# A change to a kernel

A Trainium2 kernel in raw Bass. Each change is traced through the code before it is run; then its result is given, and at the end why.

## The inputs

From the reference program:

~~~python
kernel_name = 'mk_vit_tower_d2_tok_img256_r4_5aeefe'
~~~

The reference program's inputs, by name, type and shape:

~~~text
x: float32 [128, 1, 84, 84]
L0_tok_weight: float32 [1600, 64]
L0_tok_bias: float32 [64]
L0_attn_Wq: float32 [64, 64]
L0_attn_Wk: float32 [64, 64]
L0_attn_Wv: float32 [64, 64]
L0_ffn_hl_w: float32 [4, 16, 64]
L0_ffn_hl_b: float32 [4, 16]
L0_ffn_wq: float32 [4, 4, 16, 16]
L0_ffn_wk: float32 [4, 16, 16]
L0_ffn_wv: float32 [4, 16, 16]
L0_ffn_gate_w: float32 [4, 4, 64]
L0_ffn_gate_b: float32 [4, 4]
L0_ffn_ln_g: float32 [16]
L0_ffn_ln_b: float32 [16]
L0_ffn_fc1_w: float32 [16, 16]
L0_ffn_fc1_b: float32 [16]
L0_ffn_fc2_w: float32 [16, 16]
L0_ffn_fc2_b: float32 [16]
L0_ffn_fnorm_g: float32 [16]
L0_ffn_fnorm_b: float32 [16]
L0_ffn_fgate_w: float32 [4, 64]
L1_attn_Wq: float32 [64, 64]
L1_attn_bq: float32 [64]
L1_attn_Wk: float32 [64, 64]
L1_attn_bk: float32 [64]
L1_attn_Wv: float32 [64, 64]
L1_attn_bv: float32 [64]
L1_attn_Wo: float32 [64, 64]
L1_attn_bo: float32 [64]
L1_ffn_W1: float32 [64, 256]
L1_ffn_b1: float32 [256]
L1_ffn_Wg: float32 [256, 8]
L1_ffn_bg: float32 [8]
L1_ffn_Wd: float32 [8, 256, 64]
L1_ffn_bd: float32 [8, 64]
~~~

## The kernel

This version passes the check below. Parts that the changes do not touch are left out, as marked.

~~~python
import concourse.bass as bass
from concourse import mybir
from contextlib import ExitStack
B, S, D = 128, 5, 64
PH, PW, SW = 64, 25, 12
PAIRS = (SW * (S - 1) + PW + 1) // 2
STEPS = SW // 2
NH, DH, NE = 4, 16, 4
NC = NE * NH
HID, E = 256, 8
KC = HID // 128
EPS, EPS_FFN = 1e-5, 1e-8
S0 = 3
S1 = S - S0
WARM_GATES = 42
WN = E * D + E
VW = 2 * D + NH
FW = VW + NE * NC
HALF = E // 2 * D
WA_N = E + HALF
ACT_TOKENS, DVE_TOKENS = (0, 2), (1, 3)
XCHUNKS = [(7, 9), (9, 12), (12, 18), (18, 24), (24, 30), (30, PAIRS), (0, 4), (4, 7)]
W_LAST = 2 * 2 * D
W_AT = [W_LAST + D, 0, 2 * D] + [W_LAST + D + 2 * D * (j - 2) for j in range(3, STEPS)]
WSPLIT = W_LAST
def table(*entries):
    at, found = 0, {}
    for name, count in entries:
        found[name] = (at, count)
        at += count
    return found, at
TOKB, N_TOKB = table(("tok_b", S * D), ("ones", 128))
WA, N_WA = table(("q", D), ("k", D), ("v", D), ("centre", D))
WB, N_WB = table(("hl_t", D + 1), ("hl", D), ("centre", D), ("mean", NH), ("bd_vt", D), ("bd_g", NE * NC), ("bd_q", NE * D),
                 ("bd_k", D), ("fc1", D), ("fc2", D), ("ln_g", 1), ("ln_b", 1), ("fn_g", 1), ("fn_b", 1),
                 ("fg_block", NH * NH), ("fg_t", NH))
WC, N_WC = table(("q", D), ("k", D), ("bk", 1), ("bq", 1), ("v", D), ("bv", 1), ("o_t", D), ("bo", D),
                 ("ones", 128), ("w1", HID))
ROWS, N_ROWS = table(("gate_b", NC), ("bg", E), ("first", E), ("ln_g", D), ("ln_b", D),
                     ("fn_g", D), ("fn_b", D))
def vit_tower_kernel(nc: bass.Bass, x: bass.AP, w_tok: bass.AP, tokb: bass.AP, ident_in: bass.AP, wa: bass.AP,
# ... lines 42 to 44 left out
    ALU = mybir.AluOpType
    ACT = mybir.ActivationFunctionType
    X = mybir.AxisListType.X
    ctx = ExitStack()
    with ctx:
        def sb(name, shape, dt=fp32):
            return ctx.enter_context(nc.sbuf_tensor(name, shape, dt))
        def sem(name):
            return ctx.enter_context(nc.semaphore(name))
# ... lines 54 to 59 left out
        wc_sb = sb("wc_sb", [D + 1, N_WC])
        rows_sb = sb("rows_sb", [128, N_ROWS])
        onehot_sb = sb("onehot_sb", [NH, NH, 128])
        bd_sb = sb("bd_sb", [S * E, S * D])
        gate_rows_sb = sb("gate_rows_sb", [128, NE, NE * D])
        wd_sb = sb("wd_sb", [128, KC, WN])
        a0_t1 = sb("a0_t1", [D, D])
        a0_u = sb("a0_u", [D, D])
# ... lines 68 to 145 left out
        fg = sb("fg", [B, S, NH])
        fgm = sb("fgm", [B, S])
        fge = sb("fge", [B, S, NH])
        fgr = sb("fgr", [B, S])
        gT = sb("gT", [128, KC, S, B])
        mlm = sb("mlm", [B, S])
        ml = sb("ml", [B, S, E])
        me = sb("me", [B, S, E])
        mt2 = sb("mt2", [B, S, E])
        msel = sb("msel", [B, S, E])
        mcm = sb("mcm", [B, S])
        mr = sb("mr", [B, S])
        mt = sb("mt", [B, S, E])
        wsel = sb("wsel", [B, S, E])
        wselT = sb("wselT", [S * E, B])
        yprod = sb("yprod", [B, S, E + 1, D])
        fin = sb("fin", [B, S, D])
        c_eps = sb("c_eps", [128, 1])
        c_epsf = sb("c_epsf", [128, 1])
        psum = ctx.enter_context(nc.psum_tensor("psum", [128, 8, 512], fp32))
        bank = [psum[:, i, :] for i in range(8)]
        def part(tile, tab, name, n=None):
            a, c = tab[name]
            return tile[0:n, a:a + c] if n else tile[:, a:a + c]
        wt_in = [sem("wt_in0"), sem("wt_in1")]
        x_in = [sem(f"x_in{m}") for m in range(len(XCHUNKS))]
        tokb_in = sem("tokb_in")
        ident_in_s = sem("ident_in_s")
        wa_in = sem("wa_in")
        wb_in = sem("wb_in")
        wc_in = sem("wc_in")
# ... lines 177 to 226 left out
        g_ready = sem("g_ready")
        gate_b_ready = sem("gate_b_ready")
        iszero_ready = sem("iszero_ready")
        sxc_mm = sem("sxc_mm")
        sxc_ready = sem("sxc_ready")
        yc_ready = sem("yc_ready")
        f1_ready = sem("f1_ready")
        gained = sem("gained")
        fo_ready = sem("fo_ready")
        fc1_ready = sem("fc1_ready")
        hT_ready = sem("hT_ready")
        fc2_ready = sem("fc2_ready")
        fgl_mm = sem("fgl_mm")
        w1_ready = sem("w1_ready")
        gT_ready = sem("gT_ready")
        mlog_ready = sem("mlog_ready")
        y_dve = sem("y_dve")
        y_act = sem("y_act")
        y_last = sem("y_last")
        yprod_act = sem("yprod_act")
        wsel_ready = sem("wsel_ready")
        wsel_turned = sem("wsel_turned")
        wselT_ready = sem("wselT_ready")
        base_ready = sem("base_ready")
        base_in = sem("base_in")
        fin_ready = sem("fin_ready")
        out_done = [sem("out_done0"), sem("out_done1")]
        dve_step = sem("dve_step")
        act_step = sem("act_step")
        pool_step = sem("pool_step")
        fix_step = sem("fix_step")
        block = ctx.enter_context(nc.Block())
        def over(ap, n, at):
            shape = list(ap.shape)
            return ap.unsqueeze(at).broadcast_to(shape[:at] + [n] + shape[at:])
        LO, HI = slice(0, S0), slice(S0, S)
        def gate_products(engine, s):
            n = (s + 1) * NE
            return engine.tensor_tensor(gprod[s][:, 0:n, :].rearrange("b k (f h) -> b k f h", h=NH),
                                        gt[:, 0:s + 1, :].rearrange("b t (e f h) -> b (t e) f h", e=NE, h=NH),
                                        over(fp[:, s, 0:s + 1, :].rearrange("b t (e h) -> b (t e) h", h=NH), NE, 2),
                                        ALU.mult)
        def mixed_products(engine, t):
            return engine.tensor_tensor(mixp[:, t, t:S, :].rearrange("b s (n d) -> b s n d", n=NH),
                                        over(sxv[:, t, D:2 * D].rearrange("b (n d) -> b n d", n=NH), S - t, 1),
                                        over(pc[:, t:S, t, :], DH, 3), ALU.mult)
        @block.sync
        def _(sp):
            def load_x(m):
                a, b = XCHUNKS[m]
                sp.dma_start(x_sb[:, a:b, :], x[:, a:b, :]).then_inc(x_in[m], 16)
            sp.dma_start(wt_sb[:, 0:WSPLIT], w_tok[:, 0:WSPLIT]).then_inc(wt_in[0], 16)
            load_x(0)
            sp.dma_start(wt_sb[:, WSPLIT:], w_tok[:, WSPLIT:]).then_inc(wt_in[1], 16)
            load_x(1)
            load_x(2)
            sp.dma_start(wa_sb[:, :], wa).then_inc(wa_in, 16)
            for m in range(3, len(XCHUNKS)):
                load_x(m)
            sp.dma_start(ident[:, :], ident_in).then_inc(ident_in_s, 16)
            sp.dma_start(wb_sb[:, :], wb).then_inc(wb_in, 16)
            sp.dma_start(wc_sb[:, :], wc).then_inc(wc_in, 16)
            sp.dma_start(rows_sb[:, :], rows).then_inc(rows_in, 16)
            sp.dma_start(onehot_sb[:, :, :], onehot).then_inc(onehot_in, 16)
            sp.dma_start(gate_rows_sb[:, :, :], gate_rows).then_inc(gate_rows_in, 16)
            sp.dma_start(bd_sb[:, :], bd).then_inc(bd_in, 16)
            sp.dma_start(wd_sb[:, :, :], wd).then_inc(wd_in, 16)
            for i, (a, b) in enumerate(((0, S - 1), (S - 1, S))):
                sp.wait_ge(fin_ready, i + 1)
                sp.dma_start(out[:, a:b, :], fin[:, a:b, :]).then_inc(out_done[i], 16)
            for i in range(2):
                sp.wait_ge(out_done[i], 16)
        @block.gpsimd
        def _(pool):
            G = nc.gpsimd
            MUL = ALU.mult
            pool.dma_start(tokb_sb[:, :], tokb).then_inc(tokb_in, 16)
            def attention(k, src):
                pool.wait_ge(h_ready, 2 * k - 1)
                pool.wait_ge(q_hi_ready, k)
                for s in range(S1):
                    last = G.tensor_tensor(prod[:, S0 + s, :, :], over(q_hi[:, s, :], S, 1), src[:, :, :], MUL)
                last.then_inc(sprod_hi, 1)
                if k == 2:
                    G.tensor_tensor(hb[:, :, :], h[:, :, :], over(a1_c[:, 1:1 + D], S, 1), ALU.add).then_inc(hb_ready, 1)
                pool.wait_ge(v_ready, k)
                pool.wait_ge(p_ready, k)
                for s in range(S0, S):
                    last = G.tensor_tensor(pvp[:, s, :, :], v_sb[:, :, :], over(p[:, s, :], D, 2), MUL)
                last.then_inc(pvp_hi, 1)
            attention(1, h)
            pool.wait_ge(rows_in, 16)
            for s in range(S):
                last = G.tensor_copy(gprod[s][:, (s + 1) * NE, :], part(rows_sb, ROWS, "gate_b"))
            last.then_inc(gate_b_ready, 1)
            pool.wait_ge(sxv_act, 2)
            pool.wait_ge(sxv_dve, 1)
            for i, s in enumerate((4, 3)):
                n = s + 1
                pool.wait_ge(fq_ready, i + 1)
                G.tensor_tensor(fprod[s][:, :, :].rearrange("b t (e c) -> b t e c", e=NE),
                                over(fq_hi[:, s - S0, :].rearrange("b (e c) -> b e c", e=NE), n, 1),
                                over(sxv[:, 0:n, 0:D], NE, 2), MUL).then_inc(fprod_ready, 1)
            G.tensor_scalar(iszero[:, :, :], sxv[:, :, 0:D], 0.0, None, ALU.is_equal).then_inc(iszero_ready, 1)
            pool.wait_ge(g_ready, 1)
            pool.wait_ge(fp_ready, 1)
            gate_products(G, 4).then_inc(gprod_ready, 1)
            pool.wait_ge(pc_ready, 1)
            for t in (2, 3, 4):
                mixed_products(G, t).then_inc(mixp_pool, 1)
            pool.wait_ge(gained, 1)
            pool.wait_ge(rstd_ready, 4)
            G.tensor_tensor(xh[:, :, :], f1g[:, :, :].rearrange("b s (n d) -> b (s n) d", n=NH),
                            over(rs[:, :], DH, 2), MUL).then_inc(pool_step, 1)
            pool.wait_ge(pool_step, 1)
            G.tensor_tensor(fo[:, :, :], xh[:, :, :].rearrange("b (s n) d -> b s (n d)", n=NH),
                            over(part(rows_sb, ROWS, "fn_b"), S, 1), ALU.add).then_inc(fo_ready, 1)
            attention(2, h)
        @block.tensor
        def _(pe):
            def mm(o, lhsT, rhs, start=True, stop=True, **k):
                return nc.tensor.matmul(o, lhsT, rhs, start=start, stop=stop, **k)
            def keep_warm(n, spare=7):
                for _ in range(n):
                    mm(bank[spare][:, :], idle[:, :], idle[:, 0:1].broadcast_to([128, 512]))
            def turn(k, src, wait_lo, n_lo, wait_hi, n_hi, hi_first=False):
                for lo in ((False, True) if hi_first else (True, False)):
                    pe.wait_ge(*((wait_lo, n_lo) if lo else (wait_hi, n_hi)))
                    for s in range(S)[LO if lo else HI]:
                        o = bank[1][0:D, s * B:(s + 1) * B] if lo else bank[2][0:D, (s - S0) * B:(s - S0 + 1) * B]
                        last = nc.tensor.transpose(o, src[:, s, :], ident[:, :])
                    last.then_inc(turned_lo if lo else turned_hi, 1)
            def attention(k, w, extra):
                n = 2 * D + extra
                pe.wait_ge(aT_hi, [0, 1, 5][k])
                for s in range(S0, S):
                    last = mm(bank[4][:, (s - S0) * n:(s - S0 + 1) * n], aT[0:D, s, :], w[:, 0:n])
                last.then_inc(qv_hi_mm, 1)
                pe.wait_ge(aT_lo, [0, 1, 5][k])
                for s in range(S0):
                    last = mm(bank[3][:, s * n:(s + 1) * n], aT[0:D, s, :], w[:, 0:n])
                last.then_inc(qv_lo_mm, 1)
            def attended_hi(k, residual):
                hi = bank[2][:, 0:S1 * D]
                mm(hi, ident[:, :], residual[:, HI, :], stop=False)
                pe.wait_ge(pvp_hi, k)
                for t in range(S):
                    last = mm(hi, ident[:, :], pvp[:, HI, t, :], start=False, stop=(t == S - 1))
                last.then_inc(h_hi_mm, 1)
            pe.wait_ge(idle_ready, 1)
# ... lines 377 to 380 left out
            order = [q for a, b in XCHUNKS for q in range(a, b)]
            chunk = {a: m for m, (a, _) in enumerate(XCHUNKS)}
            for i, q in enumerate(order):
                m, j = divmod(q, STEPS)
                if q in chunk:
# ... lines 386 to 499 left out
            for rows, bk in ((LO, 5), (HI, 6)):
                mm(bank[bk][:, 0:(rows.stop - rows.start) * D], ident[:, :], f1[:, rows, :], stop=False,
                   skip_group_check=True)
            for i, (rows, bk) in enumerate(((LO, 5), (HI, 6))):
                pe.wait_ge(hT_ready, i + 1)
                for j, s in enumerate(range(S)[rows]):
                    last = mm(bank[bk][:, j * D:(j + 1) * D], hT[:, s, :], fc2, start=False, skip_group_check=True)
                last.then_inc(fc2_ready, 1)
            keep_warm(4)
# ... lines 509 to 526 left out
            pe.wait_ge(h_hi, 2)
            mm(bank[7][:, 0:S * D], ident[:, :], h[:, :, :], stop=False)
            keep_warm(9, spare=0)
            turn(6, xa, xa_lo, 3, xa_hi, 3)
            keep_warm(1, spare=0)
            w1 = WC["w1"][0]
            pe.wait_ge(aT_lo, 6)
            for c in range(KC):
                mm(bank[3 + c][:, 0:S0 * B], wc_sb[:, w1 + c * 128:w1 + (c + 1) * 128], aT[:, LO, :]).then_inc(w1_ready, 1)
            pe.wait_ge(aT_hi, 6)
            for c in range(KC):
                mm(bank[5 + c][:, 0:S1 * B], wc_sb[:, w1 + c * 128:w1 + (c + 1) * 128], aT[:, HI, :]).then_inc(w1_ready, 1)
            pe.wait_ge(wd_in, 16)
            def output(o, s, a, b, start=True):
                for c in range(KC):
                    last = mm(o, gT[:, c, s, :], wd_sb[:, c, a:b], start=(start and c == 0), stop=(c == KC - 1),
                              skip_group_check=not start)
                return last
            for s in range(S):
                if s in (0, S0):
                    pe.wait_ge(gT_ready, 2 if s == 0 else 4)
                last = output(bank[1 + s][:, 0:WA_N], s, 0, WA_N)
            last.then_inc(mlog_ready, 1)
            for i, s in enumerate(DVE_TOKENS):
                last = output(bank[6][:, i * HALF:(i + 1) * HALF], s, WA_N, WN)
            last.then_inc(y_dve, 1)
            pe.wait_ge(wsel_ready, 1)
            turned_w = bank[1 + ACT_TOKENS[-1]][0:S * E, WA_N:WA_N + B]
            nc.tensor.transpose(turned_w, wsel[:, :, :].rearrange("b s e -> b (s e)"), ident[:, :]).then_inc(wsel_turned, 1)
            output(bank[0][:, 0:HALF], ACT_TOKENS[0], WA_N, WN)
            pe.wait_ge(wselT_ready, 1)
            pe.wait_ge(bd_in, 16)
            mm(bank[7][:, 0:S * D], wselT[:, :], bd_sb[:, :], start=False).then_inc(base_ready, 1)
            output(bank[0][:, HALF:2 * HALF], ACT_TOKENS[1], WA_N, WN).then_inc(y_act, 1)
            output(bank[S][:, WA_N:WA_N + 3 * D], S - 1, WA_N, WN - D)
            pe.wait_ge(base_in, 1)
            output(bank[7][:, S * D:(S + 1) * D], S - 1, WN - D, WN).then_inc(y_last, 1)
        @block.scalar
        def _(act):
            A = nc.scalar
            steps = [0]
            def inverse_std(k, out_, tmp, var, scale, eps):
                act.wait_ge(var_ready, k)
                A.activation(tmp, var, ACT.Ln, bias=eps[:, :], scale=scale).then_inc(act_step, 1)
                steps[0] += 1
                act.wait_ge(act_step, steps[0])
                A.activation(out_, tmp, ACT.Exp, scale=-0.5).then_inc(rstd_ready, 1)
            def evacuate(lo, k, g=None, b=None):
                act.wait_ge(turned_lo if lo else turned_hi, k)
                n = S0 if lo else S1
                src = bank[1 if lo else 2][0:D, 0:n * B].rearrange("d (s b) -> d s b", b=B)
                dst = aT[0:D, LO if lo else HI, :]
                if g is None:
                    A.copy(dst, src).then_inc(aT_lo if lo else aT_hi, 1)
                else:
                    A.activation(dst, src, ACT.Identity, scale=g, bias=b).then_inc(aT_lo if lo else aT_hi, 1)
            def exponent(k, out_, in_, scale=1.0):
                act.wait_ge(sc_ready, k)
                A.activation(out_, in_, ACT.Exp, scale=scale).then_inc(exp_ready, 1)
            def attention(k, k_var, extra):
                evacuate(False, [0, 1, 5][k])
                evacuate(True, [0, 1, 5][k])
                n = 2 * D + extra
                hi = bank[4][:, 0:S1 * n].rearrange("b (s c) -> b s c", c=n)
                lo = bank[3][:, 0:S0 * n].rearrange("b (s c) -> b s c", c=n)
                act.wait_ge(qv_hi_mm, k)
                A.copy(q_hi[:, :, :], hi[:, :, 0:D]).then_inc(q_hi_ready, 1)
                if k == 1:
                    A.preload_act_table_set("natural_log_exp_and_others")
                inverse_std(k_var, rstd[:, :], lnv[:, :], ag[:, :, 1], 1.0, c_eps)
                act.wait_ge(rstd_ready, k_var)
                for s in range(S0, S):
                    A.activation(v_sb[:, s, :], hi[:, s - S0, D:2 * D], ACT.Copy, scale=rstd[:, s:s + 1])
                if extra:
                    A.copy(ab_sb[:, HI, :], hi[:, :, 2 * D:n])
                act.wait_ge(prod_lo, k)
                if extra:
                    A.copy(ab_sb[:, LO, :], lo[:, :, 2 * D:n]).then_inc(v_ab, 1)
                for s in range(S0):
                    last = A.activation(v_sb[:, s, :], lo[:, s, D:2 * D], ACT.Copy, scale=rstd[:, s:s + 1])
                last.then_inc(v_ready, 1)
            A.preload_act_table_set("gelu_and_others")
            act.wait_ge(prep_mm, 1)
            A.copy(a0_t1[:, :], bank[3][0:D, 0:D]).then_inc(prep_cp, 1)
            act.wait_ge(prep_mm, 2)
            A.copy(a0_u[:, :], bank[3][0:D, 0:D]).then_inc(prep_cp, 1)
            act.wait_ge(prep_mm, 3)
            A.copy(a0_w[:, :], bank[3][0:D, 0:2 * D]).then_inc(prep_cp, 1)
            act.wait_ge(tok_done, 1)
            A.activation(h[:, :, :], bank[0][:, 0:S * D].rearrange("b (s d) -> b s d", d=D), ACT.Gelu).then_inc(h_ready, 1)
            act.wait_ge(prep_mm, 4)
            A.copy(f_r[:, :], bank[6][0:D, 0:FW - D + NE * D]).then_inc(prep_cp, 1)
            attention(1, 1, 0)
            act.wait_ge(prep_mm, 5)
            A.copy(wf[:, D:], bank[6][0:D + 1, 0:FW + NE * D])
            A.copy(wf[:, 0:D], part(wb_sb, WB, "hl")).then_inc(prep_cp, 1)
            act.wait_ge(prep_mm, 6)
            A.copy(a1_t1[:, :], bank[0][0:D, 0:D])
            A.copy(a1_y[:, :], bank[0][0:D, D:2 * D + 2])
            A.copy(a1_c[:, :], bank[0][:, 192:193 + D])
            A.copy(fgp[:, :, :, NH], over(bank[0][:, 300:300 + NH], S, 1)).then_inc(prep_cp, 1)
            exponent(1, p[:, :, :], sc[:, :, :])
            act.wait_ge(prep_mm, 7)
            A.copy(a1_w[:, D:], bank[0][0:D, D:2 * D + 2])
            A.copy(a1_u[:, :], bank[0][0:D, 0:D]).then_inc(prep_cp, 1)
            def take_hi(k):
                act.wait_ge(h_hi_mm, k)
                A.copy(h[:, HI, :], bank[2][:, 0:S1 * D].rearrange("b (s d) -> b s d", d=D)).then_inc(h_hi, 1)
            act.wait_ge(prep_mm, 8)
            A.copy(a1_w[:, 0:D], bank[0][0:D, 0:D])
            A.activation(fgw[:, :], part(wb_sb, WB, "fg_block", D), ACT.Copy,
                         scale=part(wb_sb, WB, "fn_g", D)).then_inc(prep_cp, 1)
            take_hi(1)
            inverse_std(2, rstd[:, :], lnv[:, :], ag[:, :, 1], 1.0, c_eps)
            evacuate(True, 2)
            act.wait_ge(sxv_mm, 2)
            sxv_b4 = bank[4][:, 0:2 * FW].rearrange("b (s c) -> b s c", c=FW)
            A.copy(sxv[:, 2:4, :], sxv_b4[:, :, 0:VW]).then_inc(sxv_act, 1)
            act.wait_ge(sxv_mm, 3)
            A.copy(sxv[:, 4, :], bank[5][:, 0:VW]).then_inc(sxv_act, 1)
            act.wait_ge(fq_mm, 1)
            A.copy(fq_hi[:, 1, :], bank[6][:, 0:NE * D]).then_inc(fq_ready, 1)
            A.copy(gt[:, 2:4, :], sxv_b4[:, :, VW:FW])
            A.copy(gt[:, 4, :], bank[5][:, VW:FW])
            act.wait_ge(fq_mm, 4)
            A.copy(fq_hi[:, 0, :], bank[1][:, 0:NE * D]).then_inc(fq_ready, 1)
            act.wait_ge(sxv_dve, 1)
            A.copy(gt[:, 0:2, :], bank[3][:, 0:2 * FW].rearrange("b (s c) -> b s c", c=FW)[:, :, VW:FW]
                   ).then_inc(g_ready, 1)
            act.wait_ge(sxc_mm, 1)
            A.copy(sxc[:, :, :], bank[7][0:NH, 0:S * D].rearrange("b (s d) -> b s d", s=S)).then_inc(sxc_ready, 1)
            act.wait_ge(resid_mm, 1)
            A.copy(resid[:, :, :], bank[5][:, 0:S * D].rearrange("b (s d) -> b s d", s=S)).then_inc(resid_ready, 1)
            exponent(2, fp[:, LO, 0:S0, :], fs[:, LO, 0:S0, :], scale=float(DH) ** 0.5)
            act.wait_ge(iszero_ready, 1)
            A.activation(iszero[:, :, :], iszero[:, :, :], ACT.Copy, accum_out=pads[:, :]).then_inc(pads_ready, 1)
            exponent(3, fp[:, HI, :, :], fs[:, HI, :, :], scale=float(DH) ** 0.5)
            exponent(4, gs[:, :, :], lb[:, :, :])
            act.wait_ge(y_mm, 1)
# ... lines 666 to 668 left out
            evacuate(True, 3, part(wb_sb, WB, "ln_g", D), part(wb_sb, WB, "ln_b", D))
            evacuate(False, 3, part(wb_sb, WB, "ln_g", D), part(wb_sb, WB, "ln_b", D))
            evacuate(True, 4)
            evacuate(False, 4)
            inverse_std(4, rs[:, :], ls[:, :], s2[:, :], 1.0 / DH, c_epsf)
            exponent(5, fge[:, :, :], fg[:, :, :])
            attention(2, 5, 2)
            exponent(6, p[:, :, :], sc[:, :, :], scale=float(D) ** -0.5)
            take_hi(2)
            inverse_std(6, rstd[:, :], lnv[:, :], ag[:, :, 1], 1.0, c_eps)
            act.wait_ge(rstd_ready, 6)
            A.preload_act_table_set("gelu_and_others")
            evacuate(True, 6)
            for c in range(KC):
                act.wait_ge(w1_ready, 1 + c)
                A.activation(gT[:, c, LO, :], bank[3 + c][:, 0:S0 * B].rearrange("p (s b) -> p s b", b=B),
                             ACT.Gelu).then_inc(gT_ready, 1)
            for c in range(KC):
                act.wait_ge(w1_ready, 3 + c)
                A.activation(gT[:, c, HI, :], bank[5 + c][:, 0:S1 * B].rearrange("p (s b) -> p s b", b=B),
                             ACT.Gelu).then_inc(gT_ready, 1)
            act.wait_ge(gT_ready, 4)
            A.preload_act_table_set("natural_log_exp_and_others")
            exponent(7, me[:, :, :], mt[:, :, :])
            act.wait_ge(wsel_ready, 1)
            def weigh(s, first, src):
                for e in range(E // 2):
                    last = A.activation(yprod[:, s, first + e, :], src[:, e * D:(e + 1) * D], ACT.Copy,
                                        scale=wsel[:, s, first + e:first + e + 1])
                return last
            act.wait_ge(wsel_turned, 1)
            A.copy(wselT[:, :], bank[1 + ACT_TOKENS[-1]][0:S * E, WA_N:WA_N + B]).then_inc(wselT_ready, 1)
            weigh(ACT_TOKENS[0], 0, bank[1 + ACT_TOKENS[0]][:, E:WA_N])
            act.wait_ge(base_ready, 1)
            A.copy(yprod[:, :, E, :], bank[7][:, 0:S * D].rearrange("b (s d) -> b s d", s=S)).then_inc(base_in, 1)
            weigh(ACT_TOKENS[1], 0, bank[1 + ACT_TOKENS[1]][:, E:WA_N])
            act.wait_ge(y_act, 1)
            for i, s in enumerate(ACT_TOKENS):
                weigh(s, E // 2, bank[0][:, i * HALF:(i + 1) * HALF]).then_inc(yprod_act, 1)
        @block.vector
        def _(dve):
            V = nc.vector
            MUL, ADD, SUB = ALU.mult, ALU.add, ALU.subtract
            steps = [0]
            def step(ins):
                steps[0] += 1
                ins.then_inc(dve_step, 1)
                return steps[0]
            def done(n):
                dve.wait_ge(dve_step, n)
            def link(ins):
                done(step(ins))
            V.memset(idle[:, :], 0.0).then_inc(idle_ready, 1)
            V.memset(aT[D:D + 1, :, :], 1.0)
# ... lines 723 to 725 left out
            V.memset(c_eps[:, :], EPS)
            link(V.memset(c_epsf[:, :], EPS_FFN))
            def statistics(k_var, k_hi=0):
                for s in range(S):
                    if k_hi and s == S0:
                        dve.wait_ge(h_hi, k_hi)
                    last = V.bn_stats(st[:, s, :], h[:, s, :])
                link(last)
                for s in range(S):
                    last = V.bn_aggr(ag[:, s, :], st[:, s, :])
                last.then_inc(var_ready, 1)
                dve.wait_ge(var_ready, k_var)
            def normalise(k_var, k_hi):
                statistics(k_var, k_hi)
                link(V.tensor_tensor(xc[:, :, :], h[:, :, :], over(ag[:, :, 0], D, 2), SUB))
                dve.wait_ge(rstd_ready, k_var)
                V.tensor_tensor(xa[:, LO, :], xc[:, LO, :], over(rstd[:, LO], D, 2), MUL).then_inc(xa_lo, 1)
                V.tensor_tensor(xa[:, HI, :], xc[:, HI, :], over(rstd[:, HI], D, 2), MUL).then_inc(xa_hi, 1)
            def evacuate_hi(k):
                dve.wait_ge(turned_hi, k)
                V.tensor_copy(aT[0:D, HI, :], bank[2][0:D, 0:S1 * B].rearrange("d (s b) -> d s b", b=B)
                              ).then_inc(aT_hi, 1)
            def attention(k, k_var, k_exp, residual):
                statistics(k_var)
                dve.wait_ge(qv_lo_mm, k)
                n = 2 * D if k == 1 else 2 * D + 2
                V.tensor_tensor(prod[:, LO, :, :],
                                over(bank[3][:, 0:S0 * n].rearrange("b (s c) -> b s c", c=n)[:, :, 0:D], S, 2),
                                over(h[:, :, :], S0, 1), MUL).then_inc(prod_lo, 1)
                dve.wait_ge(prod_lo, k)
                n_lo = step(V.tensor_reduce(sc[:, LO, :], prod[:, LO, :, :], X, ADD))
                dve.wait_ge(rstd_ready, k_var)
                n_rr = step(V.tensor_tensor(rr[:, :, :], over(rstd[:, :], S, 2), over(rstd[:, :], S, 1), MUL))
                if k == 2:
                    dve.wait_ge(v_ab, 1)
                    n = step(V.tensor_tensor(ab[:, :], ab_sb[:, :, 0], rstd[:, :], MUL))
                    n2 = step(V.tensor_tensor(ab2[:, :], ab_sb[:, :, 1], rstd[:, :], MUL))
                    done(n)
                    link(V.tensor_scalar(ab[:, :], ab[:, :], a1_c[:, 0:1], None, ADD))
                    n_rr = step(V.tensor_tensor(abst[:, :, :], over(ab[:, :], S, 2), over(ab2[:, :], S, 1), ADD))
                dve.wait_ge(sprod_hi, k)
                link(V.tensor_reduce(sc[:, HI, :], prod[:, HI, :, :], X, ADD))
                link(V.tensor_tensor(sc[:, :, :], sc[:, :, :], rr[:, :, :], MUL))
                if k == 2:
                    link(V.tensor_tensor(sc[:, :, :], sc[:, :, :], abst[:, :, :], ADD))
                link(V.tensor_reduce(mx[:, :], sc[:, :, :], X, ALU.max))
                V.tensor_tensor(sc[:, :, :], sc[:, :, :], over(mx[:, :], S, 2), SUB).then_inc(sc_ready, 1)
                dve.wait_ge(exp_ready, k_exp)
                link(V.tensor_reduce(sm[:, :], p[:, :, :], X, ADD))
                link(V.reciprocal(sm[:, :], sm[:, :]))
                scale = float(D) ** -0.5 if k == 1 else 1.0
                V.scalar_tensor_tensor(p[:, :, :], p[:, :, :], scale, over(sm[:, :], S, 2), MUL, MUL).then_inc(p_ready, 1)
                dve.wait_ge(p_ready, k)
                dve.wait_ge(v_ready, k)
                link(V.tensor_tensor(pvp[:, LO, :, :], over(v_sb[:, :, :], S0, 1), over(p[:, LO, :], D, 3), MUL))
                link(V.tensor_reduce(att[:, :, :], pvp[:, LO, :, :].rearrange("b s t d -> b s d t"), X, ADD))
                if k == 2:
                    dve.wait_ge(hb_ready, 1)
                return V.tensor_tensor(h[:, LO, :], residual[:, LO, :], att[:, :, :], ADD)
# ... lines 785 to 804 left out
            def score_sums(s):
                return V.tensor_reduce(fs[:, s, 0:s + 1, :].rearrange("b t c -> b (t c)"),
                                       fprod[s][:, :, :].rearrange("b t (c d) -> b (t c) d", d=DH), X, ADD)
            blocks = ((LO, S0), (HI, S))
            def by_key(t, g):
                return t[:, blocks[g][0], 0:blocks[g][1], :].rearrange("b s t c -> b s c t")
            def key_max(g):
                return V.tensor_reduce(fm[:, blocks[g][0], :], by_key(fs, g), X, ALU.max)
            def less_max(g):
                rows, n = blocks[g]
                V.tensor_tensor(fs[:, rows, 0:n, :], fs[:, rows, 0:n, :], over(fm[:, rows, :], n, 2), SUB
                                ).then_inc(sc_ready, 1)
            def key_sum(g):
                return V.tensor_reduce(fr[:, blocks[g][0], :], by_key(fp, g), X, ADD)
            def inverse(g):
                return V.reciprocal(fr[:, blocks[g][0], :], fr[:, blocks[g][0], :])
            def normal(g):
                rows, n = blocks[g]
                return V.tensor_tensor(fp[:, rows, 0:n, :], fp[:, rows, 0:n, :], over(fr[:, rows, :], n, 2), MUL)
            def gate_sums(s):
                return V.tensor_reduce(lg[:, s, :], gprod[s][:, :, :].rearrange("b k c -> b c k"), X, ADD)
# ... lines 826 to 875 left out
            def fix(ins):
                fixes[0] += 1
                ins.then_inc(fix_step, 1)
                dve.wait_ge(fix_step, fixes[0])
# ... lines 880 to 902 left out
            def by_gate(t):
                return t[:, :, :].rearrange("b s (e h) -> b s e h", h=NH)
# ... lines 905 to 951 left out
            link(V.tensor_tensor(f1g[:, :, :], xh_s, over(part(rows_sb, ROWS, "ln_g"), S, 1), MUL))
            V.tensor_tensor(f1[:, :, :], f1g[:, :, :], over(part(rows_sb, ROWS, "ln_b"), S, 1), ADD).then_inc(f1_ready, 1)
            dve.wait_ge(aT_lo, 3)
            n_m1T = [step(V.tensor_scalar(m1T[:, LO, :], aT[0:D, LO, :], 0.0, None, ALU.not_equal))]
            dve.wait_ge(f1_ready, 1)
            n_m1 = step(V.tensor_scalar(m1[:, :, :], f1[:, :, :], 0.0, None, ALU.not_equal))
            for i, (rows, bk) in enumerate(((LO, 3), (HI, 4))):
# ... lines 959 to 961 left out
                dve.wait_ge(fc1_ready, i + 1)
                done(n_m1T[i])
                n = rows.stop - rows.start
                V.scalar_tensor_tensor(hT[0:D, rows, :], bank[bk][0:D, 0:n * B].rearrange("d (s b) -> d s b", b=B),
                                       0.0, m1T[:, rows, :], ALU.max, MUL).then_inc(hT_ready, 1)
            n_y = []
            for i, (rows, bk) in enumerate(((LO, 5), (HI, 6))):
                dve.wait_ge(fc2_ready, i + 1)
                n = rows.stop - rows.start
                n_y.append(step(V.tensor_tensor(y_s[:, rows, :], bank[bk][:, 0:n * D].rearrange("b (s d) -> b s d", s=n),
                                                m1[:, rows, :], MUL)))
            n_s1, n_sq = [], []
            for i, g in enumerate(halves):
                done(n_y[i])
                n_s1.append(step(V.tensor_reduce(s1[:, g], y[:, g, :], X, ADD)))
            for i, g in enumerate(halves):
                done(n_s1[i])
                V.scalar_tensor_tensor(yc[:, g, :], over(s1[:, g], DH, 2), -1.0 / DH, y[:, g, :], MUL, ADD
                                       ).then_inc(yc_ready, 1)
            for i, g in enumerate(halves):
                dve.wait_ge(yc_ready, i + 1)
                n_sq.append(step(V.tensor_tensor(sq[:, g, :], yc[:, g, :], yc[:, g, :], MUL)))
            for i, g in enumerate(halves):
                done(n_sq[i])
                last = V.tensor_reduce(s2[:, g], sq[:, g, :], X, ADD)
            last.then_inc(var_ready, 1)
            V.tensor_tensor(f1g[:, :, :], yc[:, :, :].rearrange("b (s n) d -> b s (n d)", n=NH),
                            over(part(rows_sb, ROWS, "fn_g"), S, 1), MUL).then_inc(gained, 1)
            dve.wait_ge(rstd_ready, 4)
            dve.wait_ge(fgl_mm, 1)
            n_fgp = step(V.tensor_tensor(fgp[:, :, :, 0:NH],
                                         bank[0][:, 0:S * NC].rearrange("b (s f n) -> b s f n", s=S, f=NH),
                                         over(rs[:, :].rearrange("b (s n) -> b s n", n=NH), NH, 2), MUL))
            done(n_fgp)
            link(V.tensor_reduce(fg[:, :, :], fgp[:, :, :, :], X, ADD))
            link(V.tensor_reduce(fgm[:, :], fg[:, :, :], X, ALU.max))
            V.tensor_tensor(fg[:, :, :], fg[:, :, :], over(fgm[:, :], NH, 2), SUB).then_inc(sc_ready, 1)
            dve.wait_ge(exp_ready, 5)
            link(V.tensor_reduce(fgr[:, :], fge[:, :, :], X, ADD))
            link(V.reciprocal(fgr[:, :], fgr[:, :]))
            link(V.tensor_tensor(fge[:, :, :], fge[:, :, :], over(fgr[:, :], NH, 2), MUL))
            dve.wait_ge(fo_ready, 1)
            fo3 = fo[:, :, :].rearrange("b s (n d) -> b (s n) d", n=NH)
            link(V.tensor_tensor(yc[:, :, :], fo3, over(fge[:, :, :].rearrange("b s n -> b (s n)"), DH, 2), MUL))
            V.tensor_tensor(h[:, :, :], h[:, :, :], yc[:, :, :].rearrange("b (s n) d -> b s (n d)", n=NH), ADD
                            ).then_inc(h_ready, 1)
            dve.wait_ge(h_ready, 3)
            attention(2, 5, 6, hb).then_inc(h_ready, 1)
            dve.wait_ge(h_ready, 4)
            normalise(6, 2)
            evacuate_hi(6)
            dve.wait_ge(mlog_ready, 1)
            link(V.tensor_tensor(ml[:, :, :], psum[:, 1:1 + S, 0:E], over(part(rows_sb, ROWS, "bg"), S, 1), ADD))
            link(V.tensor_reduce(mlm[:, :], ml[:, :, :], X, ALU.max))
            V.tensor_tensor(mt[:, :, :], ml[:, :, :], over(mlm[:, :], E, 2), SUB).then_inc(sc_ready, 1)
            dve.wait_ge(sc_ready, 7)
            n_code = step(V.scalar_tensor_tensor(mt2[:, :, :], mt[:, :, :], 0.0, over(part(rows_sb, ROWS, "first"), S, 1),
                                                 ALU.is_equal, MUL))
            dve.wait_ge(exp_ready, 7)
            n_sum = step(V.tensor_reduce(mr[:, :], me[:, :, :], X, ADD))
            done(n_code)
            n_max = step(V.tensor_reduce(mcm[:, :], mt2[:, :, :], X, ALU.max))
            done(n_sum)
            n_rec = step(V.reciprocal(mr[:, :], mr[:, :]))
            done(n_max)
            n_sel = step(V.tensor_tensor(msel[:, :, :], mt2[:, :, :], over(mcm[:, :], E, 2), ALU.is_equal))
            done(n_sel)
            V.tensor_tensor(wsel[:, :, :], msel[:, :, :], over(mr[:, :], E, 2), MUL).then_inc(wsel_ready, 1)
            dve.wait_ge(wsel_ready, 1)
            def weigh(s, first, n, src):
                return step(V.tensor_tensor(yprod[:, s, first:first + n, :], src.rearrange("b (e c) -> b e c", e=n),
                                            over(wsel[:, s, first:first + n], D, 2), MUL))
            def expert_sums(s):
                return V.tensor_reduce(fin[:, s, :], yprod[:, s, :, :].rearrange("b e c -> b c e"), X, ADD)
            for s in DVE_TOKENS:
                weigh(s, 0, E // 2, bank[1 + s][:, E:WA_N])
            dve.wait_ge(y_dve, 1)
            for i, s in enumerate(DVE_TOKENS):
                n = weigh(s, E // 2, E // 2, bank[6][:, i * HALF:(i + 1) * HALF])
            dve.wait_ge(base_in, 1)
            done(n)
            for s in DVE_TOKENS:
                expert_sums(s)
            dve.wait_ge(y_last, 1)
            weigh(S - 1, 0, E - 1, bank[S][:, E:WN - D])
            n = weigh(S - 1, E - 1, 1, bank[7][:, S * D:(S + 1) * D])
            for i, s in enumerate(ACT_TOKENS):
                dve.wait_ge(yprod_act, i + 1)
                last = expert_sums(s)
            last.then_inc(fin_ready, 1)
            done(n)
            expert_sums(S - 1).then_inc(fin_ready, 1)
def kernel(**inputs):
    import numpy as np
    import concourse.bacc as _bacc
    from concourse import mybir as _mybir
    from concourse.bass_utils import run_bass_kernel_spmd as _run
    i = {k: np.asarray(v) for k, v in inputs.items()}
    f = np.float32
    x = i["x"][:, 0, :PH, :2 * PAIRS].reshape(B, PH, PAIRS, 2).transpose(3, 1, 2, 0).reshape(128, PAIRS, B)
    wt = i["L0_tok_weight"].reshape(PH, PW, D)
    tok = np.zeros((2, PH, D + STEPS * 2 * D), f)
    tok[0, :, W_LAST:W_LAST + D] = wt[:, PW - 1]
    for j in range(STEPS):
        for c in range(2):
            a = W_AT[j]
            tok[c, :, a:a + D] = wt[:, SW + 2 * j + c]
            tok[c, :, a + D:a + 2 * D] = wt[:, 2 * j + c]
    tok = tok.reshape(128, -1)
    def heads(w):
        m = np.zeros((NH, w.shape[1], NH, w.shape[2]), f)
        for n in range(NH):
            m[n, :, n, :] = w[n]
        return m.reshape(NH * w.shape[1], NH * w.shape[2])
    def same(w):
        return heads(np.broadcast_to(w, (NH, DH, DH)))
    def row(a, b):
        return np.concatenate([a, b.reshape(1, -1)], axis=0)
    def pack(tab, n, rows, **blocks):
        a = np.zeros((rows, n), f)
        for name, block in blocks.items():
            block = block if block.ndim == 2 else block.reshape(-1, 1)
            a[:block.shape[0], tab[name][0]:tab[name][0] + block.shape[1]] = block
        return a
    def all_rows(v):
        return np.broadcast_to(v.reshape(1, -1), (128, v.size))
    tokb = pack(TOKB, N_TOKB, 1, tok_b=np.tile(i["L0_tok_bias"], S)[None], ones=np.ones((1, 128), f))
    wa = pack(WA, N_WA, D, q=i["L0_attn_Wq"], k=i["L0_attn_Wk"], v=i["L0_attn_Wv"].T,
# ... lines 1090 to 1101 left out
    wb = pack(WB, N_WB, D + 1, hl_t=np.concatenate([hl, hb[:, None]], axis=1), hl=row(hl.T, hb),
# ... lines 1103 to 1106 left out
              fc1=row(same(i["L0_ffn_fc1_w"].T), np.tile(i["L0_ffn_fc1_b"], NH)),
              fc2=row(same(i["L0_ffn_fc2_w"].T), np.tile(i["L0_ffn_fc2_b"], NH)),
              ln_g=np.tile(i["L0_ffn_ln_g"], NH), ln_b=np.tile(i["L0_ffn_ln_b"], NH),
              fn_g=np.tile(i["L0_ffn_fnorm_g"], NH), fn_b=np.tile(i["L0_ffn_fnorm_b"], NH),
# ... lines 1111 to 1114 left out
    rows = pack(ROWS, N_ROWS, 128, gate_b=all_rows(i["L0_ffn_gate_b"].T), bg=all_rows(i["L1_ffn_bg"]),
                first=all_rows(np.arange(E, 0, -1, dtype=f)),
                ln_g=all_rows(np.tile(i["L0_ffn_ln_g"], NH)), ln_b=all_rows(np.tile(i["L0_ffn_ln_b"], NH)),
                fn_g=all_rows(np.tile(i["L0_ffn_fnorm_g"], NH)), fn_b=all_rows(np.tile(i["L0_ffn_fnorm_b"], NH)))
# ... lines 1119 to 1126 left out
    for name, a in (("x", x), ("w_tok", tok), ("tokb", tokb), ("ident", np.eye(128, dtype=f)), ("wa", wa), ("wb", wb),
# ... lines 1128 to 1130 left out
        args.append(nc.dram_tensor(f"in_{name}", a.shape, _mybir.dt.from_np(a.dtype), kind="ExternalInput").ap())
    args.append(nc.dram_tensor("out_0", (B, S, D), _mybir.dt.from_np(np.dtype(f)), kind="ExternalOutput").ap())
# ... lines 1133 to 1136 left out
~~~

## The check

Each version is built for the chip and then run in the instruction-level simulator with its race detector on. The run must end, and the outputs must be finite and agree with the reference within bounds. A version can fail by a data race, a semaphore race, a deadlock, NaN or inf, wrong values, a read of memory that it has not written, or a refusal by the build. The simulator fills memory that was never written with NaN and refuses most reads of bytes that still belong to an earlier tile.

## Change 1, to the kernel above

~~~diff
--- before.py
+++ after.py
@@ -18,7 +18,7 @@
 FW = VW + NE * NC
 HALF = E // 2 * D
 WA_N = E + HALF
-ACT_TOKENS, DVE_TOKENS = (0, 2), (1, 3)
+POOL_TOKENS, ACT_TOKEN, DVE_TOKEN = (0, 2), 3, 1
 XCHUNKS = [(7, 9), (9, 12), (12, 18), (18, 24), (24, 30), (30, PAIRS), (0, 4), (4, 7)]
 W_LAST = 2 * 2 * D
 W_AT = [W_LAST + D, 0, 2 * D] + [W_LAST + D + 2 * D * (j - 2) for j in range(3, STEPS)]
@@ -158,7 +158,9 @@
         mt = sb("mt", [B, S, E])
         wsel = sb("wsel", [B, S, E])
         wselT = sb("wselT", [S * E, B])
-        yprod = sb("yprod", [B, S, E + 1, D])
+        y_sb = sb("y_sb", [B, 2, 2, HALF])
+        yprod = sb("yprod", [B, S, E, D])
+        ysum = sb("ysum", [B, S, D])
         fin = sb("fin", [B, S, D])
         c_eps = sb("c_eps", [128, 1])
         c_epsf = sb("c_epsf", [128, 1])
@@ -239,7 +241,11 @@
         fgl_mm = sem("fgl_mm")
         w1_ready = sem("w1_ready")
         gT_ready = sem("gT_ready")
-        mlog_ready = sem("mlog_ready")
+        y_first = sem("y_first")
+        y_first_in = sem("y_first_in")
+        y_second_in = sem("y_second_in")
+        y_pool = sem("y_pool")
+        yprod_pool = sem("yprod_pool")
         y_dve = sem("y_dve")
         y_act = sem("y_act")
         y_last = sem("y_last")
@@ -247,8 +253,6 @@
         wsel_ready = sem("wsel_ready")
         wsel_turned = sem("wsel_turned")
         wselT_ready = sem("wselT_ready")
-        base_ready = sem("base_ready")
-        base_in = sem("base_in")
         fin_ready = sem("fin_ready")
         out_done = [sem("out_done0"), sem("out_done1")]
         dve_step = sem("dve_step")
@@ -342,6 +346,14 @@
             G.tensor_tensor(fo[:, :, :], xh[:, :, :].rearrange("b (s n) d -> b s (n d)", n=NH),
                             over(part(rows_sb, ROWS, "fn_b"), S, 1), ALU.add).then_inc(fo_ready, 1)
             attention(2, h)
+            pool.wait_ge(wsel_ready, 1)
+            pool.wait_ge(y_second_in, 1)
+            for i, s in enumerate(POOL_TOKENS):
+                for half in range(2):
+                    e = slice(half * E // 2, (half + 1) * E // 2)
+                    last = G.tensor_tensor(yprod[:, s, e, :], y_sb[:, i, half, :].rearrange("b (e c) -> b e c", c=D),
+                                           over(wsel[:, s, e], D, 2), MUL)
+                last.then_inc(yprod_pool, 1)
         @block.tensor
         def _(pe):
             def mm(o, lhsT, rhs, start=True, stop=True, **k):
@@ -545,22 +557,22 @@
             for s in range(S):
                 if s in (0, S0):
                     pe.wait_ge(gT_ready, 2 if s == 0 else 4)
-                last = output(bank[1 + s][:, 0:WA_N], s, 0, WA_N)
-            last.then_inc(mlog_ready, 1)
-            for i, s in enumerate(DVE_TOKENS):
-                last = output(bank[6][:, i * HALF:(i + 1) * HALF], s, WA_N, WN)
-            last.then_inc(y_dve, 1)
+                output(bank[1 + s][:, 0:WA_N], s, 0, WA_N).then_inc(y_first, 1)
+            for i, s in enumerate(POOL_TOKENS):
+                last = output(bank[0][:, i * HALF:(i + 1) * HALF], s, WA_N, WN)
+            last.then_inc(y_pool, 1)
+            output(bank[6][:, 0:HALF], DVE_TOKEN, WA_N, WN).then_inc(y_dve, 1)
+            output(bank[S][:, WA_N:WA_N + 3 * D], S - 1, WA_N, WN - D).then_inc(y_dve, 1)
+            pe.wait_ge(y_first_in, 1)
             pe.wait_ge(wsel_ready, 1)
-            turned_w = bank[1 + ACT_TOKENS[-1]][0:S * E, WA_N:WA_N + B]
+            turned_w = bank[1 + POOL_TOKENS[-1]][0:S * E, WA_N:WA_N + B]
             nc.tensor.transpose(turned_w, wsel[:, :, :].rearrange("b s e -> b (s e)"), ident[:, :]).then_inc(wsel_turned, 1)
-            output(bank[0][:, 0:HALF], ACT_TOKENS[0], WA_N, WN)
+            pe.wait_ge(yprod_act, 1)
+            output(bank[1 + ACT_TOKEN][:, 0:HALF], ACT_TOKEN, WA_N, WN).then_inc(y_act, 1)
+            output(bank[7][:, S * D:(S + 1) * D], S - 1, WN - D, WN, start=False)
             pe.wait_ge(wselT_ready, 1)
             pe.wait_ge(bd_in, 16)
-            mm(bank[7][:, 0:S * D], wselT[:, :], bd_sb[:, :], start=False).then_inc(base_ready, 1)
-            output(bank[0][:, HALF:2 * HALF], ACT_TOKENS[1], WA_N, WN).then_inc(y_act, 1)
-            output(bank[S][:, WA_N:WA_N + 3 * D], S - 1, WA_N, WN - D)
-            pe.wait_ge(base_in, 1)
-            output(bank[7][:, S * D:(S + 1) * D], S - 1, WN - D, WN).then_inc(y_last, 1)
+            mm(bank[7][:, 0:S * D], wselT[:, :], bd_sb[:, :], start=False).then_inc(y_last, 1)
         @block.scalar
         def _(act):
             A = nc.scalar
@@ -689,22 +701,24 @@
                              ACT.Gelu).then_inc(gT_ready, 1)
             act.wait_ge(gT_ready, 4)
             A.preload_act_table_set("natural_log_exp_and_others")
+            for i, s in enumerate(POOL_TOKENS):
+                act.wait_ge(y_first, s + 1)
+                last = A.copy(y_sb[:, i, 0, :], bank[1 + s][:, E:WA_N])
+            last.then_inc(y_first_in, 1)
             exponent(7, me[:, :, :], mt[:, :, :])
+            act.wait_ge(y_pool, 1)
+            A.copy(y_sb[:, :, 1, :], bank[0][:, 0:2 * HALF].rearrange("b (s c) -> b s c", s=2)).then_inc(y_second_in, 1)
+            def weigh(first, src):
+                for e in range(E // 2):
+                    last = A.activation(yprod[:, ACT_TOKEN, first + e, :], src[:, e * D:(e + 1) * D], ACT.Copy,
+                                        scale=wsel[:, ACT_TOKEN, first + e:first + e + 1])
+                return last
             act.wait_ge(wsel_ready, 1)
-            def weigh(s, first, src):
-                for e in range(E // 2):
-                    last = A.activation(yprod[:, s, first + e, :], src[:, e * D:(e + 1) * D], ACT.Copy,
-                                        scale=wsel[:, s, first + e:first + e + 1])
-                return last
+            weigh(0, bank[1 + ACT_TOKEN][:, E:WA_N]).then_inc(yprod_act, 1)
             act.wait_ge(wsel_turned, 1)
-            A.copy(wselT[:, :], bank[1 + ACT_TOKENS[-1]][0:S * E, WA_N:WA_N + B]).then_inc(wselT_ready, 1)
-            weigh(ACT_TOKENS[0], 0, bank[1 + ACT_TOKENS[0]][:, E:WA_N])
-            act.wait_ge(base_ready, 1)
-            A.copy(yprod[:, :, E, :], bank[7][:, 0:S * D].rearrange("b (s d) -> b s d", s=S)).then_inc(base_in, 1)
-            weigh(ACT_TOKENS[1], 0, bank[1 + ACT_TOKENS[1]][:, E:WA_N])
+            A.copy(wselT[:, :], bank[1 + POOL_TOKENS[-1]][0:S * E, WA_N:WA_N + B]).then_inc(wselT_ready, 1)
             act.wait_ge(y_act, 1)
-            for i, s in enumerate(ACT_TOKENS):
-                weigh(s, E // 2, bank[0][:, i * HALF:(i + 1) * HALF]).then_inc(yprod_act, 1)
+            weigh(E // 2, bank[1 + ACT_TOKEN][:, 0:HALF]).then_inc(yprod_act, 1)
         @block.vector
         def _(dve):
             V = nc.vector
@@ -1010,7 +1024,8 @@
             dve.wait_ge(h_ready, 4)
             normalise(6, 2)
             evacuate_hi(6)
-            dve.wait_ge(mlog_ready, 1)
+            dve.wait_ge(y_first, S)
+            dve.wait_ge(y_first_in, 1)
             link(V.tensor_tensor(ml[:, :, :], psum[:, 1:1 + S, 0:E], over(part(rows_sb, ROWS, "bg"), S, 1), ADD))
             link(V.tensor_reduce(mlm[:, :], ml[:, :, :], X, ALU.max))
             V.tensor_tensor(mt[:, :, :], ml[:, :, :], over(mlm[:, :], E, 2), SUB).then_inc(sc_ready, 1)
@@ -1032,25 +1047,29 @@
                 return step(V.tensor_tensor(yprod[:, s, first:first + n, :], src.rearrange("b (e c) -> b e c", e=n),
                                             over(wsel[:, s, first:first + n], D, 2), MUL))
             def expert_sums(s):
-                return V.tensor_reduce(fin[:, s, :], yprod[:, s, :, :].rearrange("b e c -> b c e"), X, ADD)
-            for s in DVE_TOKENS:
-                weigh(s, 0, E // 2, bank[1 + s][:, E:WA_N])
+                return step(V.tensor_reduce(ysum[:, s, :], yprod[:, s, :, :].rearrange("b e c -> b c e"), X, ADD))
+            base = bank[7][:, 0:S * D].rearrange("b (s d) -> b s d", s=S)
+            weigh(DVE_TOKEN, 0, E // 2, bank[1 + DVE_TOKEN][:, E:WA_N])
             dve.wait_ge(y_dve, 1)
-            for i, s in enumerate(DVE_TOKENS):
-                n = weigh(s, E // 2, E // 2, bank[6][:, i * HALF:(i + 1) * HALF])
-            dve.wait_ge(base_in, 1)
+            n = weigh(DVE_TOKEN, E // 2, E // 2, bank[6][:, 0:HALF])
             done(n)
-            for s in DVE_TOKENS:
-                expert_sums(s)
+            expert_sums(DVE_TOKEN)
+            dve.wait_ge(yprod_pool, 1)
+            expert_sums(POOL_TOKENS[0])
+            dve.wait_ge(y_dve, 2)
+            weigh(S - 1, 0, E - 1, bank[S][:, E:WN - D])
+            dve.wait_ge(yprod_pool, 2)
+            expert_sums(POOL_TOKENS[1])
             dve.wait_ge(y_last, 1)
-            weigh(S - 1, 0, E - 1, bank[S][:, E:WN - D])
             n = weigh(S - 1, E - 1, 1, bank[7][:, S * D:(S + 1) * D])
-            for i, s in enumerate(ACT_TOKENS):
-                dve.wait_ge(yprod_act, i + 1)
-                last = expert_sums(s)
-            last.then_inc(fin_ready, 1)
+            dve.wait_ge(yprod_act, 2)
+            n_sum = expert_sums(ACT_TOKEN)
             done(n)
-            expert_sums(S - 1).then_inc(fin_ready, 1)
+            n = expert_sums(S - 1)
+            done(n_sum)
+            V.tensor_tensor(fin[:, 0:S - 1, :], base[:, 0:S - 1, :], ysum[:, 0:S - 1, :], ADD).then_inc(fin_ready, 1)
+            done(n)
+            V.tensor_tensor(fin[:, S - 1, :], base[:, S - 1, :], ysum[:, S - 1, :], ADD).then_inc(fin_ready, 1)
 def kernel(**inputs):
     import numpy as np
     import concourse.bacc as _bacc
~~~

### Trace

1. The diff, hunk by hunk:
- Constants: `POOL_TOKENS` (0, 2), `ACT_TOKEN` 3, `DVE_TOKEN` 1.
- Buffers: new `y_sb` [128,2,2,256] and `ysum` [128,5,64]. `yprod` drops its ninth row.
- Semaphores: `y_first`, `y_first_in`, `y_second_in`, `y_pool`, `yprod_pool` come in. `mlog_ready`, `base_ready`, `base_in` go.
- GpSimd: four products from `y_sb` into `yprod`.
- TensorE: `y_first` per token. Bank 0 takes tokens 0 and 2, bank 6 token 1, and bank 5 columns 264:456 move up. Bank 4 is rewritten for token 3. Bank 7 columns 320:384 use `start=False`.
- ScalarE: copies into `y_sb`, and weighs token 3 only.
- VectorE: new waits before `ml`, sums into `ysum`, and `fin = base + ysum`.

2. Sizes. HALF = 256, WA_N = 264, WN = 520. Bank 0 holds 2×256 = 512 columns, exactly one bank. Token 4 takes bank 5 columns 264:456, and `bank[S][:, E:WN - D]` is 8:456, which is 448 = 7×64. The eighth expert is bank 7 columns 320:384. `y_sb` costs 4 KiB per partition; `ysum` adds 1.25 KiB and `yprod` loses 1.25 KiB. The full total cannot be formed because allocations are left out.

3. Does GpSimd touch PSUM? Its operands are `y_sb`, `wsel` and `yprod`, all SBUF. For half 0 and 1, `e` is 0:4 and 4:8; the source is [128,4,64] and `over(wsel[:, s, e], D, 2)` is [128,4,64]. Shapes agree.

4. Who writes `y_sb`? `A.copy(y_sb[:, i, 0, :], ...)` runs for i = 0, 1, then `A.copy(y_sb[:, :, 1, :], ...)` increments `y_second_in`. ScalarE is strict FIFO by the Trainium skill's PSUM page, and `wait_ge(sc_ready, 7)` on VectorE's step after `y_first_in` additionally puts the first copies' completion before the later one. GpSimd waits `y_second_in` and `wsel_ready`, so both inputs are written.

5. Bank reuse at the start. Banks 1 and 2 were emptied before `aT_lo` and `aT_hi` reached 6. Banks 3 and 4 carried the low `w1` products; token 0 waits `gT_ready` 2. Bank 5 (token 4) and bank 6 follow `gT_ready` 4. Bank 0 already received `keep_warm(9, spare=0)`, so its old reader is no new concern.

6. Does `start=False` in bank 7 accumulate onto stale data from `keep_warm`'s default bank? `mm(bank[7][:, 0:S * D], ident, h, stop=False)` starts a group, and the Trainium skill's PSUM page says such a first matmul clears the bits of the whole 2 KiB bank in the quadrants written. Later warm-up uses bank 0. Columns 320:384 therefore have clear bits: c = 0 overwrites, c = 1 adds. Bits on 0:320 remain set, so the last `wselT` product adds to `h`. This also removes the former need for `base_in`.

7. Banks 3 and 4. The transpose writes bank 3, 264:392, after `y_first_in` (ScalarE has read 8:264) and `wsel_ready` (VectorE has read 0:8). Bank 4 columns 0:256 are overwritten after `yprod_act` 1, which the last piece of `weigh(0, ...)` raises. VectorE's read of bank 4 precedes `wsel_ready`. Both are closed, the first at bank level even though its columns are disjoint.

8. Banks 1 and 3 are read by ScalarE and by VectorE's `ml` add. `dve.wait_ge(y_first_in, 1)` separates the two engines' reads.

9. Bank 5. VectorE runs
`V.tensor_tensor(ml, psum[:, 1:1 + S, 0:E], ...)`
after `y_first` ≥ 5 and `y_first_in` ≥ 1. It reads columns 0:8 of banks 1 to 5. TensorE, after raising `y_first` to 5, issues bank 0 (four matmuls), bank 6 (two), then
`output(bank[S][:, WA_N:WA_N + 3 * D], S - 1, WA_N, WN - D)`
into bank 5. Which wait holds it until VectorE has read bank 5? `pe.wait_ge(y_first_in, 1)` and `pe.wait_ge(wsel_ready, 1)` both come after this line. The removed order had this output after `wsel_ready`. Nothing before it on TensorE depends on VectorE's `ml` read.

10. Could `y_first_in` order it anyway? It gates VectorE's start only, and is raised by ScalarE after an activation table load and two copies. It delays the read towards TensorE's write. All 128 partitions are used by both accesses, so quadrants do not separate them. Bytes are disjoint (0:8 against 264:456), but the Trainium skill's PSUM page says a TensorE write and a VectorE read of one bank and quadrant collide even at disjoint columns, and asks for semaphores by bank. A rough schedule puts the read before the write: six matmuls of 256 columns stand between, against a table load and two copies started earlier. Actual overlap is thus possible rather than certain, while the missing order is certain.

11. Remaining waits. The deadlock chain: `y_first` 3 → `y_first_in` → `sc_ready` 7 → `exp_ready` 7 → `wsel_ready` → `yprod_act` 1 → `y_act`; `wsel_turned` → `wselT_ready` → `y_last`. ScalarE's `y_pool` wait needs nothing from TensorE's later waits. No cycle exists.

12. VectorE's tail. `done(n)` covers token 1's products; `yprod_pool` 1 and 2 cover tokens 0 and 2; `yprod_act` 2 covers token 3; the second `done(n)` covers both products of token 4. `done(n_sum)` covers `ysum` 0 to 3, and the last `done(n)` covers `ysum` 4. `base` is read after `y_last`, with one PSUM input per add. Each output is residual, bias product and eight experts, as before. `fin_ready` rises once per half in order.

13. Weighing. Values, shapes and the semaphore chain hold. The single open fault is the bank 5 write beside VectorE's bank 5 read, ordered by no semaphore. A detector that judges order by bank should report it; one that reports only real overlap might not. The forecast is a PSUM bank conflict, with moderate confidence.

Verdict before the run: it fails with a data race (chance of passing: 38 in 100).

### Result

The version failed with a data race.

~~~text
PsumBankConflict: PSUM bank conflict (core 0): DVE READ(psum) and the earlier PE WRITE(psum) both use PSUM bank 5, partitions 0-31, and nothing orders them: the earlier instruction is PE instruction #330 and engine DVE is only synchronized with PE instructions through #322.
Prior Instruction I-528 :  PE Matmult out=[dt.float32@psum_set+2824:[[4096, 128], [1, 192]]] in=[dt.float32@wd_sb_set+784:[[1040, 128], [1, 192]], dt.float32@gT_set+1152:[[1280, 128], [1, 128]]] start_tensor_calc=False stop_tensor_calc=True tile_size=(128, 128) tile_position=(0, 0)  update:S[y_dve]++1
Current Instruction I-1090 : DVE TensorTensor wait:S[y_first_in]>=1 out=[dt.float32@ml_set:[[40, 128], [1, 40]]] in=[dt.float32@psum_set+512:[[4096, 128], [512, 5], [1, 8]], dt.float32@rows_sb_set+16:[[288, 128], [0, 5], [1, 8]]] op=AluOpType.add  update:S[dve_step]++1
~~~

## Trying a fix

Step 9 found this fault: the message's PE write I-528, `update:S[y_dve]`, is the moved token 4 output into bank 5, and DVE I-1090 is the `ml` add. A repair must put that output behind `wsel_ready`, which follows the `ml` read.

~~~diff
--- before.py
+++ after.py
@@ -563,9 +563,9 @@
             last.then_inc(y_pool, 1)
             output(bank[6][:, 0:HALF], DVE_TOKEN, WA_N, WN).then_inc(y_dve, 1)
-            output(bank[S][:, WA_N:WA_N + 3 * D], S - 1, WA_N, WN - D).then_inc(y_dve, 1)
             pe.wait_ge(y_first_in, 1)
             pe.wait_ge(wsel_ready, 1)
             turned_w = bank[1 + POOL_TOKENS[-1]][0:S * E, WA_N:WA_N + B]
             nc.tensor.transpose(turned_w, wsel[:, :, :].rearrange("b s e -> b (s e)"), ident[:, :]).then_inc(wsel_turned, 1)
+            output(bank[S][:, WA_N:WA_N + 3 * D], S - 1, WA_N, WN - D).then_inc(y_dve, 1)
             pe.wait_ge(yprod_act, 1)
             output(bank[1 + ACT_TOKEN][:, 0:HALF], ACT_TOKEN, WA_N, WN).then_inc(y_act, 1)
~~~

The bank 5 output now follows `wsel_ready`, whose producer completes after the `ml` read. VectorE waits for `y_dve` 2 only after raising `wsel_ready`, so no cycle arises, and the counts stay at two. Buffers are unchanged. Banks 0, 3, 4 and 6 recount as ordered. The main remaining risk is the bank 7 group: a `start=False` output with its own stop now precedes the closing product, which the first failure may have hidden. Chance of passing: 87 in 100.

The patched version passed the check.

The pass confirms that `wsel_ready` orders VectorE's bank 5 read before the moved output, and that the check accepts the bank 7 group; the patched version was not run on a chip. The patch cures the fault. It gives up the early issue of token 4's bank 5 output, which can no longer overlap the work that leads to `wsel_ready`. The sentence before the diff that a repair must put that output behind `wsel_ready` is too strict: a wait on the `ml` read's own completion would be enough, and narrower.

## Why change 1 failed

The deciding rule comes from the message and the Trainium skill's PSUM page: order is needed per bank and quadrant, even where columns are disjoint. Before the change this output stood behind `pe.wait_ge(wsel_ready, 1)`, which VectorE raises only after the `ml` read. On a chip, overlap in time would raise `PSUM_COLLISION` and could corrupt the read, by that page; not run.

The trace in hindsight. The forecast before the first run was right, and step 9 decided it. Step 10 is false in "A rough schedule puts the read before the write"; its "started earlier" is supported for the table load alone, since the two copies stand behind it. The message calls the PE write the earlier instruction. The table load starts only after `gT_ready` 4, the same event that releases tokens 3 and 4, so it leads the six matmuls by about those two tokens' four, and the Trainium skill's ScalarE page gives about 2.66 µs for it; the schedule was a guess. Step 6 is false in "This also removes the former need for `base_in`". That need goes because ScalarE's copy of bank 7 is dropped and VectorE reads `base` after `y_last`; `start=False` instead keeps the set bits on 0:320 for the later `wselT` product. The first result settles step 13's doubt: the checker reports missing order by bank. The patched version's pass bears out that this was the only fault the check would report.

To carry over. When a TensorE output is moved ahead of a wait, list every other engine's read or write of that PSUM bank in the same 32-partition quadrants, however few or disjoint its columns, and find the wait that still orders each one before or after the output.
